# A change to a kernel

A Trainium2 kernel in Tile for eight cores. Each change is traced through the code before it is run; then its result is given, and at the end why.

## The inputs

From the reference program:

~~~python
kernel_name = 'mk_conv_seq_d1_conv_nchw256_4e88a3'
~~~

The reference program's inputs, by name, type and shape, before any split over the cores:

~~~text
x: bfloat16 [32, 256, 80, 80]
L0_conv_w1: bfloat16 [128, 256]
L0_conv_bn1_g: bfloat16 [128]
L0_conv_bn1_b: bfloat16 [128]
L0_conv_bn1_m: bfloat16 [128]
L0_conv_bn1_v: bfloat16 [128]
L0_conv_router_w: bfloat16 [4, 128]
L0_conv_router_b: bfloat16 [4]
L0_conv_ew: bfloat16 [4, 128, 128, 3, 3]
L0_conv_ebn_g: bfloat16 [4, 128]
L0_conv_ebn_b: bfloat16 [4, 128]
L0_conv_ebn_m: bfloat16 [4, 128]
L0_conv_ebn_v: bfloat16 [4, 128]
L0_conv_w3: bfloat16 [256, 128]
L0_conv_bn3_g: bfloat16 [256]
L0_conv_bn3_b: bfloat16 [256]
L0_conv_bn3_m: bfloat16 [256]
L0_conv_bn3_v: bfloat16 [256]
~~~

## The kernel

This version passes the check below.

~~~python
from concourse import bass, mybir
from concourse.libnrt import PhysicalAddress, get_dma_mask_from_physical, logical_to_physical_core_id
from concourse.masks import make_identity
BF = mybir.dt.bfloat16
F32 = mybir.dt.float32
ALU = mybir.AluOpType
ACTF = mybir.ActivationFunctionType
AX = mybir.AxisListType
NB = 4
T = 800
H2 = 400
TT = 100
NT = T // TT
NX = 10
ND = 6
NR = 12
UNITS = 33
AL = 2
E = 4
EPS = 0.001
P0 = "L0_conv_"
def input_shard_spec():
    return {}
def _pa(logical):
    return PhysicalAddress.from_phys(logical_to_physical_core_id(logical, 0))
def kernel(tc, ins, outs):
    nc = tc.nc
    out = outs[0]
    POOL = mybir.EngineType.Pool
    pid = nc.partition_id()
    is0 = pid == 0
    not0 = pid != 0
    oo = out[:].rearrange("b (h c) y x -> b c h (y x)", h=2)
    xx = ins["x"][:].rearrange("b (h c) y x -> b c h (y x)", h=2)
    with (
        tc.sbuf_pool(name="const", bufs=1) as cp,
        tc.sbuf_pool(name="slots", bufs=1) as sp,
        tc.sbuf_pool(name="xin", bufs=3) as xp,
        tc.sbuf_pool(name="work", bufs=2) as wp,
        tc.sbuf_pool(name="yes", bufs=5) as yp,
        tc.sbuf_pool(name="fin", bufs=3) as fp,
        tc.sbuf_pool(name="route", bufs=2) as rp,
        tc.psum_pool(name="mm", bufs=4) as pp,
    ):
        x0 = [sp.tile([128, 2 * H2], BF, name=f"x0{i}") for i in range(2)]
        xring = [sp.tile([128, 2 * T], BF, name=f"xr{i}") for i in range(NX)]
        slots = [sp.tile([128, 7, 2 * T], BF, name=f"slot{i}") for i in range(NB)]
        ident = cp.tile([128, 128], BF, name="ident")
        pls, xgs, xhs, xis, parts, wds, yes, prs, pos, sos, fins = {}, {}, {}, {}, {}, {}, {}, {}, {}, {}, {}
        def place(u, r):
            return (0, r * T + u * H2, H2) if u < 2 else (u - 1, r * T, T)
        def ntok(u):
            return H2 if u < 2 else T
        def xtile(u):
            return x0[u][:] if u < 2 else xring[u % NX][:]
        def hv(ap, n):
            return ap[:, :2 * n].rearrange("p (h t) -> p h t", h=2)
        def jv(ap, n):
            return ap[:, :n].rearrange("p (j t) -> p j t", t=H2)
        def conv(u):
            n = ntok(u)
            nj = n // H2
            xt = hv(xtile(u), n)
            ps = pp.tile([128, 2, 512], F32, name="ps", tag="mm")
            for k in range(2):
                for j in range(nj):
                    nc.tensor.matmul(ps[:, j, :H2], lhsT=w1T[:, k, :], rhs=xt[:, k, j * H2:(j + 1) * H2], start=(k == 0), stop=(k == 1))
            xis[u] = xi = fp.tile([128, T], BF, name="xi")
            nc.scalar.activation(out=jv(xi, n), in_=ps[:, :nj, :H2], func=ACTF.Silu, scale=sc[:, 0:1], bias=sh[:, 0:1])
        def route_l(u):
            xi = xis[u]
            nt = ntok(u) // TT
            pl = pp.tile([128, NT, E], F32, name="pl", tag="mm")
            for t in range(nt):
                nc.tensor.matmul(pl[:TT, t, :], lhsT=xi[:, t * TT:(t + 1) * TT], rhs=rwT[:], start=True, stop=True)
            def small(name, *shape):
                return rp.tile([128, NT, *shape], F32, name=name)[:TT, :nt]
            L = small("L", E)
            if u > 1:
                nc.vector.tensor_tensor(out=L, in0=pl[:TT, :nt], in1=rbt[:TT, :nt], op=ALU.add)
            else:
                pls[u] = pl
            parts[u] = L, small("rank", E), small("mask", E), small("ml", E), rp.tile([128, NT], F32, name="s2")[:TT, :nt], small("d", E), small("gt", E, E), small("eq", E, E)
        def add_bias(u):
            nt = ntok(u) // TT
            nc.vector.tensor_tensor(out=parts[u][0], in0=pls[u][:TT, :nt], in1=rbt[:TT, :nt], op=ALU.add)
        def route_steps(u):
            L, rank, mask, ml, s2, d, gt, eq = parts[u]
            nt = ntok(u) // TT
            v = nc.vector
            lj = L.unsqueeze(2).to_broadcast([TT, nt, E, E])
            le = L.unsqueeze(3).to_broadcast([TT, nt, E, E])
            return [
                lambda: v.tensor_tensor(out=eq, in0=lj, in1=le, op=ALU.is_equal),
                lambda: v.tensor_tensor(out=gt, in0=lj, in1=le, op=ALU.is_gt),
                lambda: v.tensor_tensor(out=eq, in0=eq, in1=tri[:TT, :nt], op=ALU.mult),
                lambda: v.tensor_tensor(out=gt, in0=gt, in1=eq, op=ALU.add),
                lambda: v.tensor_reduce(out=rank, in_=gt, axis=AX.X, op=ALU.add),
                lambda: v.tensor_scalar(out=mask, in0=rank, scalar1=1.5, scalar2=None, op0=ALU.is_lt),
                lambda: v.tensor_tensor(out=ml, in0=mask, in1=L, op=ALU.mult),
                lambda: v.tensor_reduce(out=s2, in_=ml, axis=AX.X, op=ALU.add),
                lambda: v.scalar_tensor_tensor(out=d, in0=s2.unsqueeze(2).to_broadcast([TT, nt, E]), scalar=-0.5, in1=L, op0=ALU.mult, op1=ALU.add),
            ]
        def run(steps):
            for f in steps:
                f()
        def route_t(u):
            L, rank, mask, ml, s2, d, gt, eq = parts[u]
            nt = ntok(u) // TT
            nc.scalar.activation(out=d, in_=d, func=ACTF.Tanh)
            wds[u] = wd = rp.tile([128, NT, E], BF, name="wd")
            nc.vector.scalar_tensor_tensor(out=wd[:TT, :nt], in0=d, scalar=1.0, in1=mask, op0=ALU.add, op1=ALU.mult)
        def expert(u, e):
            xi, n = xis[u], ntok(u)
            nj = n // H2
            pe_ = pp.tile([128, 2, 512], F32, name="pe_", tag="mm")
            for j in range(nj):
                nc.tensor.matmul(pe_[:, j, :H2], lhsT=ewT[:, e, :], rhs=xi[:, j * H2:(j + 1) * H2], start=True, stop=True)
            yes[u, e] = ye = yp.tile([128, T], BF, name="ye")
            nc.scalar.activation(out=jv(ye, n), in_=pe_[:, :nj, :H2], func=ACTF.Silu, scale=sc[:, 1 + e:2 + e], bias=sh[:, 1 + e:2 + e])
        def weigh(u, e):
            if e == 0:
                prs[u] = wp.tile([128, E, T], BF, name="pr")
            wd, ye, pr, n = wds[u], yes[u, e], prs[u], ntok(u)
            pb = pp.tile([128, 2, 512], F32, name="pb", tag="mm")
            for t in range(n // TT):
                j, q = divmod(t, NT // 2)
                nc.tensor.matmul(pb[:, j, q * TT:(q + 1) * TT], lhsT=wd[:TT, t, e:e + 1].to_broadcast([TT, 128]), rhs=ident[:TT, :TT], start=True, stop=True)
            nc.vector.tensor_tensor(out=jv(pr[:, e, :], n), in0=pb[:, :n // H2, :H2], in1=jv(ye, n), op=ALU.mult)
            if e == 1 and u > 1:
                nc.vector.tensor_tensor(out=pr[:, 0, :n], in0=pr[:, 0, :n], in1=pr[:, 1, :n], op=ALU.add)
        def proj(u, e, halves=(0, 1)):
            if e == 1 and u > 1:
                return
            pr = prs[u]
            for h in halves:
                if e == 0 and u < 2:
                    po = pp.tile([128, 2, 512], F32, name="po", tag="mm") if h == 0 else po
                    pos[u, h] = po[:, h:h + 1]
                elif e == 0:
                    pos[u, h] = pp.tile([128, 2, 512], F32, name="po", tag="mm")
                for j in range(ntok(u) // H2):
                    nc.tensor.matmul(pos[u, h][:, j, :H2], lhsT=w3T[:, h, :], rhs=pr[:, e, j * H2:(j + 1) * H2], start=(e == 0), stop=(e == E - 1))
        def last_act(u, halves=(0, 1)):
            n = ntok(u)
            for h in halves:
                sos[u, h] = so = wp.tile([128, T], BF, name="so")
                nc.scalar.activation(out=jv(so, n), in_=pos[u, h][:, :n // H2, :H2], func=ACTF.Silu, scale=sc[:, 5 + h:6 + h], bias=sh[:, 5 + h:6 + h])
        def add_steps(u):
            n = ntok(u)
            fins[u] = fp.tile([128, 2 * T], BF, name="fin")
            fin, xt = hv(fins[u], n), hv(xtile(u), n)
            return [
                lambda: nc.vector.tensor_tensor(out=fin[:, 0, :], in0=sos[u, 0][:, :n], in1=xt[:, 0, :], op=ALU.add),
                lambda: nc.vector.tensor_tensor(out=fin[:, 1, :], in0=sos[u, 1][:, :n], in1=xt[:, 1, :], op=ALU.add),
            ]
        def xsrc(u, r):
            b, c, n = place(u, r)
            return xx[b][:, :, c:c + n]
        def helper(u):
            return 2 + u % 6
        def helper1(u):
            return 2 + (u + 3) % 6
        def senders(u):
            h = helper(u + 3) if u + 3 in range(NR, UNITS) else 7
            return [q for q in (1, 2, 4, 5, 7, 3, 6) if q != h] + [h]
        def send(u):
            s = u % NB
            n = ntok(u)
            slot, fin = slots[s], fins[u]
            late, helped = range(ND, UNITS), range(NR, UNITS)
            lx, sx = u + 6, u + 4
            if lx in helped:
                xgs[lx] = xp.tile([128, 2 * T], BF, name="xg")
            if lx in late:
                xhs[lx] = xp.tile([128, 2 * T], BF, name="xh")
            for arm in tc.SwitchCoreId([POOL], n=128):
                r = arm.logical % 8
                base = arm.logical - r
                me = int(arm)
                if r == 0:
                    if u % 2 == 0 and NB <= u + AL < UNITS:
                        z = (u + AL) % NB
                        done = u + AL - NB
                        free = 0xFFFF
                        peers = []
                        for q in (4, 5, 6, 7, 1, 2, 3):
                            to = _pa(base + q)
                            bit = 1 << ((get_dma_mask_from_physical(me, to.phys) & free).bit_length() - 1)
                            free &= ~bit
                            peers.append((to, bit))
                        to, bit = peers[0]
                        cc.remote_sem_update(ack[z], pid=to.pnc, routing_id=to.rid, dma_engine_mask=bit, release=[slots[z][:], slots[z + 1][:]] + [xtile(k) for k in (done, done + 1) if k >= 2])
                        cc.remote_dma_fused([
                            bass.RemoteDMATransfer(dma_engine_mask=bit, srcs=[], dsts=[bass.Dst(None, rid=to.rid, pnc=to.pnc, write_sem=ack[z].sem)])
                            for to, bit in peers[1:]
                        ])
                    total = {q: bin(get_dma_mask_from_physical(_pa(base + q).phys, me)).count("1") for q in range(1, 8)}
                    for q in senders(u):
                        cc.wait_inc(recv[s * 7 + q - 1], total[q], acquire=[slot[:, q - 1:q, :2 * n]])
                    if sx in helped:
                        cc.wait_inc(xrecv[sx % NX], total[helper(sx)], acquire=[xtile(sx)])
                else:
                    to = _pa(base)
                    mask = get_dma_mask_from_physical(me, to.phys)
                    if u >= NB and u % 2 == 0:
                        cc.wait_inc(ack[s], 1, block_collective=True)
                    cc.remote_dma(slot[:, r - 1, :2 * n], fin[:, :2 * n], remote_sem=recv[s * 7 + r - 1], pid=to.pnc, routing_id=to.rid, dma_engine_mask=mask)
                    if sx in helped and r == helper(sx):
                        cc.remote_dma(xtile(sx), xgs[sx][:], remote_sem=xrecv[sx % NX], pid=to.pnc, routing_id=to.rid, dma_engine_mask=mask)
                    if sx in late and r == helper1(sx):
                        to1 = _pa(base + 1)
                        cc.remote_dma(xtile(sx), xhs[sx][:], remote_sem=xrecv[sx % NX], pid=to1.pnc, routing_id=to1.rid, dma_engine_mask=get_dma_mask_from_physical(me, to1.phys))
                    if sx in late and r == 1:
                        cc.wait_inc(xrecv[sx % NX], bin(get_dma_mask_from_physical(_pa(base + helper1(sx)).phys, me)).count("1"), acquire=[xtile(sx)])
                    if lx in late and r != 1:
                        nc.gpsimd.dma_start(out=hv(xtile(lx), T), in_=xsrc(lx, r))
                        if lx in helped and r == helper(lx):
                            nc.gpsimd.dma_start(out=hv(xgs[lx], T), in_=xsrc(lx, 0))
                        if r == helper1(lx):
                            nc.gpsimd.dma_start(out=hv(xhs[lx], T), in_=xsrc(lx, 1))
            for r in [0] + senders(u):
                b, c, n = place(u, r)
                src = hv(fin[:] if r == 0 else slot[:, r - 1], n)
                nc.sync.dma_start(out=oo[b][:, :, c:c + n], in_=src, cond=is0)
        with tc.collective(replica_groups=[list(range(8))], shared_outs=[s[:] for s in slots] + [x[:] for x in xring], sems=8 * NB + NX) as cc:
            recv, ack, xrecv = cc.sems[:7 * NB], cc.sems[7 * NB:8 * NB], cc.sems[8 * NB:]
            def load(u):
                b, c, n = place(u, 0)
                nc.sync.dma_start(out=hv(xtile(u), n), in_=xx[b][:, :, bass.ds(pid * T + c, n)])
            w1r = cp.tile([128, 256], BF, name="w1r")
            vec1v = cp.tile([1, 128], BF, name="vec1v")
            vec1 = cp.tile([3, 128], BF, name="vec1")
            vecev = cp.tile([4, 128], BF, name="vecev")
            vece = cp.tile([12, 128], BF, name="vece")
            vec3 = cp.tile([8, 128], BF, name="vec3")
            rwr = cp.tile([4, 128], BF, name="rwr")
            rbb = cp.tile([128, E], BF, name="rbb")
            ewr = cp.tile([128, E, 1152], BF, name="ewr")
            w3r = cp.tile([128, 2, 128], BF, name="w3r")
            w1T = cp.tile([128, 2, 128], BF, name="w1T")
            rwT = cp.tile([128, E], BF, name="rwT")
            ewT = cp.tile([128, E, 128], BF, name="ewT")
            w3T = cp.tile([128, 2, 128], BF, name="w3T")
            vt = cp.tile([128, 28], F32, name="vt")
            sc = cp.tile([128, 7], F32, name="sc")
            sh = cp.tile([128, 7], F32, name="sh")
            var = cp.tile([128, 7], F32, name="var")
            half = cp.tile([128, 7], F32, name="half")
            rbt = cp.tile([128, NT, E], F32, name="rbt")
            tri = cp.tile([128, NT, E, E], F32, name="tri")
            warm = cp.tile([128, 1], F32, name="warm")
            def load0(u):
                nc.sync.dma_start(out=hv(xtile(u), T), in_=xsrc(u, 0), cond=is0)
            def tr(dst, src, n, m, act=False):
                ps = pp.tile([128, 128], BF, name="tps", tag="mm")
                nc.tensor.transpose(ps[:m, :n], src, ident[:n, :n])
                if act:
                    nc.scalar.copy(dst, ps[:m, :n])
                else:
                    nc.vector.tensor_copy(dst, ps[:m, :n])
            def tr2(dst, src, act=True):
                ps = pp.tile([128, 2, 128], BF, name="tps2", tag="mm")
                for i in range(2):
                    nc.tensor.transpose(ps[:, i, :], src[i], ident[:])
                if act:
                    nc.scalar.copy(dst, ps[:])
                else:
                    nc.vector.tensor_copy(dst, ps[:])
            def tr_ew(e):
                tr(ewT[:, e, :], ewr[:, e, :].rearrange("o (c k) -> o c k", k=9)[:, :, 4], 128, 128, act=True)
            def scales_a(o, n, base):
                s = slice(o, o + n)
                nc.vector.tensor_scalar(out=var[:, s], in0=vt[:, base + 3 * n:base + 4 * n], scalar1=EPS, scalar2=None, op0=ALU.add)
                nc.gpsimd.tensor_tensor(out=var[:, s], in0=var[:, s], in1=half[:, s], op=ALU.pow)
            def scale_steps(o, n, base):
                s = slice(o, o + n)
                v = nc.vector
                return [
                    lambda: v.tensor_tensor(out=sc[:, s], in0=var[:, s], in1=vt[:, base:base + n], op=ALU.mult),
                    lambda: v.tensor_tensor(out=sh[:, s], in0=sc[:, s], in1=vt[:, base + 2 * n:base + 3 * n], op=ALU.mult),
                    lambda: v.tensor_tensor(out=sh[:, s], in0=vt[:, base + n:base + 2 * n], in1=sh[:, s], op=ALU.subtract),
                ]
            def spin(k):
                ps = pp.tile([128, 128], F32, name="spin", tag="mm")
                for _ in range(k):
                    nc.tensor.matmul(ps[:], lhsT=ident[:], rhs=ident[:], start=True, stop=True)
            ew = ins[P0 + "ew"][:]
            def load_ew(e):
                nc.sync.dma_start(out=ewr[:, e], in_=ew[e].rearrange("o c a b -> o (c a b)"))
            with tc.manual_schedule():
                row = lambda n: ins[P0 + n][:].unsqueeze(0)
                nc.scalar.dma_start(out=vec1v[:], in_=row("bn1_v"))
                nc.scalar.dma_start(out=w1r[:], in_=ins[P0 + "w1"][:])
                nc.scalar.dma_start(out=vec1[0:1, :], in_=row("bn1_g"))
                load(0)
                nc.sync.dma_start(out=vec1[2:3, :], in_=row("bn1_m"))
                nc.sync.dma_start(out=vec1[1:2, :], in_=row("bn1_b"))
                make_identity(nc, ident[:])
                nc.gpsimd.dma_start(out=rwr[:], in_=ins[P0 + "router_w"][:])
                nc.gpsimd.dma_start(out=rbb[:], in_=ins[P0 + "router_b"][:].unsqueeze(0).to_broadcast([128, E]))
                nc.sync.dma_start(out=vecev[:], in_=ins[P0 + "ebn_v"][:])
                for eng, i, n in ((nc.sync, 0, "ebn_g"), (nc.gpsimd, 2, "ebn_m"), (nc.gpsimd, 1, "ebn_b")):
                    eng.dma_start(out=vece[4 * i:4 * i + 4, :], in_=ins[P0 + n][:])
                nc.vector.memset(warm[:], 0.0)
                nc.scalar.activation(out=warm[:], in_=warm[:], func=ACTF.Silu)
                load_ew(0)
                load(1)
                load_ew(1)
                load_ew(2)
                load_ew(3)
                for i, n in enumerate(("bn3_g", "bn3_b", "bn3_m", "bn3_v")):
                    nc.sync.dma_start(out=vec3[2 * i:2 * i + 2, :], in_=ins[P0 + n][:].rearrange("(h c) -> h c", h=2))
                nc.sync.dma_start(out=w3r[:], in_=ins[P0 + "w3"][:].rearrange("(h o) c -> o h c", h=2))
                for u in range(2, ND):
                    load(u)
                for u in range(ND, ND + 2):
                    load0(u)
                nc.vector.memset(half[:], -0.5)
                nc.vector.memset(tri[:], 0.0)
                for e in range(1, E):
                    nc.vector.memset(tri[:, :, e, 0:e], 1.0)
                spin(6)
                tr(vt[:, 3:4], vec1v[:], 1, 128)
                scales_a(0, 1, 0)
                spin(3)
                tr2(w1T[:], [w1r[:, k * 128:(k + 1) * 128] for k in range(2)])
                spin(9)
                tr(vt[:, 0:3], vec1[:], 3, 128)
                run(scale_steps(0, 1, 0))
                conv(0)
                tr(rwT[:], rwr[:], 4, 128)
                nc.vector.tensor_copy(rbt[:], rbb[:].unsqueeze(1).to_broadcast([128, NT, E]))
                tr(vt[:, 16:20], vecev[:], 4, 128)
                scales_a(1, 4, 4)
                spin(9)
                route_l(0)
                add_bias(0)
                a, b = route_steps(0), scale_steps(1, 4, 4)
                tr_ew(0)
                run(a[:1])
                tr(vt[:, 4:16], vece[:], 12, 128)
                spin(2)
                run([b[0], a[1], b[1], a[2], b[2]] + a[3:7])
                conv(1)
                expert(0, 0)
                spin(5)
                tr_ew(1)
                spin(5)
                route_l(1)
                add_bias(1)
                c = route_steps(1)
                run([a[7], c[0], a[8], c[1]])
                tr_ew(2)
                spin(4)
                route_t(0)
                expert(0, 1)
                tr(vt[:, 20:28], vec3[:], 8, 128)
                run([c[2]])
                scales_a(5, 2, 20)
                run([c[3]])
                expert(0, 2)
                tr_ew(3)
                spin(4)
                weigh(0, 0)
                run([c[4]])
                weigh(0, 1)
                tr2(w3T[:], [w3r[:, h, :] for h in range(2)])
                run([c[5]])
                expert(0, 3)
                b = scale_steps(5, 2, 20)
                weigh(0, 2)
                run([c[6], b[0]])
                proj(0, 0)
                weigh(0, 3)
                expert(1, 0)
                run([c[7], b[1], c[8], b[2], lambda: nc.vector.tensor_scalar(out=sc[:, 5:7], in0=sc[:, 5:7], scalar1=0.5, scalar2=None, op0=ALU.mult)])
                proj(0, 1)
                proj(0, 2)
                proj(0, 3)
                last_act(0, (0,))
                a = add_steps(0)
                run(a[:1])
                route_t(1)
                last_act(0, (1,))
                run(a[1:])
                conv(2)
                expert(1, 1)
                weigh(1, 0)
                for arm in tc.SwitchCoreId([POOL], n=128):
                    if arm.logical % 8 == 0:
                        cc.wait_entry_barrier(synchronizes=[k[:] for k in slots])
                send(0)
                load0(ND + 2)
                weigh(1, 1)
                expert(1, 2)
                expert(1, 3)
                weigh(1, 2)
                weigh(1, 3)
                route_l(2)
                c, b = route_steps(2), add_steps(1)
                run(c)
                expert(2, 0)
                for e in range(E):
                    proj(1, e)
                last_act(1, (0,))
                run(b[:1])
                route_t(2)
                last_act(1, (1,))
                expert(2, 1)
                conv(3)
                run(b[1:])
                send(1)
                load0(ND + 3)
                load0(ND + 4)
                load0(ND + 5)
                weigh(2, 0)
                expert(2, 2)
                weigh(2, 1)
                expert(2, 3)
                weigh(2, 2)
                weigh(2, 3)
                route_l(3)
                c = route_steps(3)
                proj(2, 0, (0,))
                proj(2, 2, (0,))
                expert(3, 0)
                proj(2, 3, (0,))
                for e in range(E):
                    proj(2, e, (1,))
                run(c)
                last_act(2, (0,))
                b = add_steps(2)
                run(b[:1])
                route_t(3)
                last_act(2, (1,))
                run(b[1:])
                send(2)
                expert(3, 1)
                conv(4)
                weigh(3, 0)
                weigh(3, 1)
                expert(3, 2)
                expert(3, 3)
                weigh(3, 2)
                weigh(3, 3)
                route_l(4)
                c = route_steps(4)
                expert(4, 0)
                for h in range(2):
                    for e in range(E):
                        proj(3, e, (h,))
                run(c)
                last_act(3, (0,))
                b = add_steps(3)
                route_t(4)
                run(b[:1])
                last_act(3, (1,))
                expert(4, 1)
                run(b[1:])
                send(3)
                conv(5)
                weigh(4, 0)
                weigh(4, 1)
                expert(4, 2)
                weigh(4, 2)
                expert(4, 3)
                route_l(5)
                a = route_steps(5)
                conv(6)
                weigh(4, 3)
                expert(5, 0)
                for h in range(2):
                    for e in range(E):
                        proj(4, e, (h,))
                run(a)
                last_act(4)
                b = add_steps(4)
                run(b[:1])
                route_t(5)
                run(b[1:])
                send(4)
                expert(5, 1)
                weigh(5, 0)
            with tc.manual_schedule(engines={mybir.EngineType.PE, mybir.EngineType.Activation, mybir.EngineType.DVE}):
                for u in range(5, UNITS):
                    more = u + 1 < UNITS
                    if u > 5:
                        weigh(u, 0)
                        run(add_steps(u - 1))
                        send(u - 1)
                        expert(u, 1)
                    if more:
                        route_l(u + 1)
                        a = route_steps(u + 1)
                    weigh(u, 1)
                    expert(u, 2)
                    weigh(u, 2)
                    if more:
                        run(a[:5])
                    expert(u, 3)
                    if u + 2 < UNITS:
                        conv(u + 2)
                    proj(u, 0)
                    weigh(u, 3)
                    if more:
                        expert(u + 1, 0)
                    proj(u, 2)
                    proj(u, 3)
                    if more:
                        run(a[5:])
                        route_t(u + 1)
                    last_act(u)
                run(add_steps(UNITS - 1))
                send(UNITS - 1)
~~~

## The check

Each version is built for the chip and then run in the instruction-level simulator with its race detector on. The run must end, and the outputs must be finite and agree with the reference within bounds. A version can fail by a data race, a semaphore race, a deadlock, NaN or inf, wrong values, a read of memory that it has not written, or a refusal by the build. The simulator fills memory that was never written with NaN and refuses most reads of bytes that still belong to an earlier tile. Tile gives a tile its slot at its first write; tiles of one tag take their slots in the order in which the code first writes them, while other ready work may be reordered; a deadlock over slots is found when the kernel is built.

## Change 1, to the kernel above

~~~diff
--- before.py
+++ after.py
@@ -205,12 +205,12 @@
                     mask = get_dma_mask_from_physical(me, to.phys)
                     if u >= NB and u % 2 == 0:
                         cc.wait_inc(ack[s], 1, block_collective=True)
-                    cc.remote_dma(slot[:, r - 1, :2 * n], fin[:, :2 * n], remote_sem=recv[s * 7 + r - 1], pid=to.pnc, routing_id=to.rid, dma_engine_mask=mask)
+                    cc.remote_dma(slot[:, r - 1, :2 * n], fin[:, :2 * n], remote_sem=recv[s * 7 + r - 1], pid=to.pnc, routing_id=to.rid, dma_engine_mask=mask, local_sem=sent[u % 3])
                     if sx in helped and r == helper(sx):
-                        cc.remote_dma(xtile(sx), xgs[sx][:], remote_sem=xrecv[sx % NX], pid=to.pnc, routing_id=to.rid, dma_engine_mask=mask)
+                        cc.remote_dma(xtile(sx), xgs[sx][:], remote_sem=xrecv[sx % NX], pid=to.pnc, routing_id=to.rid, dma_engine_mask=mask, local_sem=sent[3])
                     if sx in late and r == helper1(sx):
                         to1 = _pa(base + 1)
-                        cc.remote_dma(xtile(sx), xhs[sx][:], remote_sem=xrecv[sx % NX], pid=to1.pnc, routing_id=to1.rid, dma_engine_mask=get_dma_mask_from_physical(me, to1.phys))
+                        cc.remote_dma(xtile(sx), xhs[sx][:], remote_sem=xrecv[sx % NX], pid=to1.pnc, routing_id=to1.rid, dma_engine_mask=get_dma_mask_from_physical(me, to1.phys), local_sem=sent[4])
                     if sx in late and r == 1:
                         cc.wait_inc(xrecv[sx % NX], bin(get_dma_mask_from_physical(_pa(base + helper1(sx)).phys, me)).count("1"), acquire=[xtile(sx)])
                     if lx in late and r != 1:
@@ -219,12 +219,21 @@
                             nc.gpsimd.dma_start(out=hv(xgs[lx], T), in_=xsrc(lx, 0))
                         if r == helper1(lx):
                             nc.gpsimd.dma_start(out=hv(xhs[lx], T), in_=xsrc(lx, 1))
+                    k = bin(mask).count("1")
+                    for v in [u - 2] + ([u - 1, u] if u == UNITS - 1 else []):
+                        if v >= 0:
+                            cc.wait_inc(sent[v % 3], k, acquire_for_writing=[fins[v][:]], block_collective=True)
+                    if sx - 2 in helped and r == helper(sx - 2):
+                        cc.wait_inc(sent[3], k, acquire_for_writing=[xgs[sx - 2][:]], block_collective=True)
+                    if sx - 2 in late and u >= 2 and r == helper1(sx - 2):
+                        k1 = bin(get_dma_mask_from_physical(me, _pa(base + 1).phys)).count("1")
+                        cc.wait_inc(sent[4], k1, acquire_for_writing=[xhs[sx - 2][:]], block_collective=True)
             for r in [0] + senders(u):
                 b, c, n = place(u, r)
                 src = hv(fin[:] if r == 0 else slot[:, r - 1], n)
                 nc.sync.dma_start(out=oo[b][:, :, c:c + n], in_=src, cond=is0)
-        with tc.collective(replica_groups=[list(range(8))], shared_outs=[s[:] for s in slots] + [x[:] for x in xring], sems=8 * NB + NX) as cc:
-            recv, ack, xrecv = cc.sems[:7 * NB], cc.sems[7 * NB:8 * NB], cc.sems[8 * NB:]
+        with tc.collective(replica_groups=[list(range(8))], shared_outs=[s[:] for s in slots] + [x[:] for x in xring], sems=8 * NB + NX + 5) as cc:
+            recv, ack, xrecv, sent = cc.sems[:7 * NB], cc.sems[7 * NB:8 * NB], cc.sems[8 * NB:8 * NB + NX], cc.sems[8 * NB + NX:]
             def load(u):
                 b, c, n = place(u, 0)
                 nc.sync.dma_start(out=hv(xtile(u), n), in_=xx[b][:, :, bass.ds(pid * T + c, n)])
~~~

### Trace

1. The diff, in order.
 - The fin `cc.remote_dma` gains `local_sem=sent[u % 3]`.
 - The xg remote DMA gains `local_sem=sent[3]`, and the xh one gains `local_sem=sent[4]`.
 - At the end of the `r != 0` arm, new Pool waits are added: `sent[v % 3]` for v = u-2 (plus u-1 and u at the last unit) on `fins[v]`, `sent[3]` on `xgs[sx - 2]`, and `sent[4]` on `xhs[sx - 2]`.
 - `sems` grows by 5, and `cc.sems` is sliced into four lists.
 - No pool changes: `xin` stays at bufs=3 (tags xg and xh), and `fin` stays at bufs=3.

2. Semaphore slicing. `sems=8 * NB + NX + 5` is 32+10+5 = 47. `recv` is 0..27, `ack` 28..31, `xrecv` 32..41 and `sent` 42..46. Previously `xrecv` was the open tail of length 10, and it is now cut at 42. The five new entries are indexed 0..4. The overview gives 256 semaphores per core, so 47 fits on that count; how many the collective may take is not printed. The slicing is closed by `cc.sems[8 * NB:8 * NB + NX]`.

3. New names. `mask` is bound in the else branch before `k = bin(mask).count("1")`, and the new waits are in that same branch. `k` inside the r == 0 list comprehension has its own scope. `fins[v]` with v = u-2 is guarded by `v >= 0`. `xgs[sx - 2]` and `xhs[sx - 2]` use index u+2. Those keys were set in send(u-4), and the first in range are 12 at u=10 (set at u=6) and 6 at u=4 (set at u=0). All exist.

4. Can increments of two fins meet one wait on `sent`? Send(0) increments sent[0], send(1) sent[1], send(2) sent[2]; send(2) then waits sent[0] for k. Send(3) reuses sent[0], issued after that wait on the same Pool queue. Middle trip u=17: it increments sent[2] and waits v=15, sent[0]; the next sent[0] increment is at u=18. Last trip u=32: it waits 30, 31, 32, which are sent[0], sent[1], sent[2]. At most three are in flight on three semaphores. The DMA page warns against two in-flight DMAs sharing a semaphore, and here each has its own. Core 0 neither sends nor waits. Whether the local count equals the number of mask bits is not printed; the remote waits count masks in the same manner.

5. Do two xg or xh transfers on one core share sent[3] or sent[4]? `helper1(u)` is 2 + (u+3)%6, so core 5 handles units 6, 12, 18 and so on. For unit 6 it sends at u=2 and waits at u=4; for unit 12 it sends at u=8. One is in flight per core. `helper` has the same period. Count for xh: k1 uses the mask toward base+1, matching the transfer's mask. The last waits fall at u=30 (unit 32), so nothing is left over.

6. Is the fin slot still available in time? Tag `fin` has three slots. fin(0) is written before send(0), and its last accessor is now the wait in send(2), `acquire_for_writing=[fins[v][:]]`. The fourth fin tile, fin(3), is first written by `b = add_steps(3)` followed by `run(b[:1])`, after send(2) in the code. In the loop, `run(add_steps(u - 1))` precedes `send(u - 1)`, so fin(u+3) follows send(u+2). Three slots suffice exactly. The DVE write waits for Pool to leave send(2), and send(2) needs nothing from fin(3).

7. The same question for xh, tag `xh`, three slots. Writes come from `nc.gpsimd.dma_start(out=hv(xhs[lx], T), ...)` with lx = u+6:
 - send(0) writes xhs[6].
 - send(1) writes xhs[7].
 - send(2) writes xhs[8], and its remote DMA reads xhs[6] (sx=6).
 - send(3) writes xhs[9] and its remote DMA reads xhs[7]. Its new wait tests sx-2 = 5, which is not in `late`.
 - send(4) has sx-2 = 6, and only here does the wait name `xhs[6][:]`.
 Before the change the last accessor of xhs[6] was in send(2), so the fourth tile in send(3) could take its slot. Now an accessor of xhs[6] lies in send(4).

8. Can xhs[9] get a slot in send(3)? The three slots belong to 6, 7 and 8. A tile's release depends on all its accessors, and xhs[6] has one in send(4). Xhs[7] has its own in send(5) and xhs[8] in send(6). So no slot is free until Pool has run the wait of send(4). That wait stands on Pool after the whole switch of send(3), which contains the first write of xhs[9]. Sends 0 to 4 are inside `with tc.manual_schedule():` with no engine list, so the order as written holds for Pool too. Send(3) needs send(4), and send(4) comes after send(3): a cycle.

9. Does the split over cores break the cycle? On the machine, core 5 alone touches xhs[6], and xhs[9] belongs to core 2 (2 + 12%6), so bytes on one core would not clash. Slots, however, are given in the one traced program: the tile is created outside the switch, and `xp` has `bufs=3` for all arms. No line gives each arm its own slots. The cycle stays.

10. Might the acquiring wait not count as an accessor? It is handed the tile's access pattern, as the other waits are handed theirs to establish order, and its purpose is to order later writers behind it. If it did not count, xhs[9] would reuse bytes touched by other cores only, and core 5's next xh is unit 12, written at send(6) after its wait at send(4). That would leave no race, so the builder's handling of this wait is the one point of doubt.

11. The xg tag repeats the fault. xgs[12] is written in send(6), sent in send(8) and waited in send(10), while the fourth tile, xgs[15], is first written in send(9). Pool is not manual there, but its switches share collective semaphores and tiles, and the xh cycle comes first.

12. Cross-core blocking by the fin waits: send(2) waits for send(0)'s transfer, which goes into slots already opened by the entry barrier and needs no acknowledgement. For u >= 4, the wait on u-2 follows an acknowledged transfer. No cross-core cycle appears.

13. Weighing. The fin tracking and the semaphore counts hold up. The xh lifetime grows from sends u..u+2 to u..u+4, while the tag keeps three slots and a fourth tile is first written in send(u+3). That is certain on every schedule of the manual part, and it is met while slots are allocated at build. The forecast is a deadlock over slots, with a pass as the alternative if the acquiring wait does not extend the tile's life.

Verdict before the run: it deadlocks (chance of passing: 22 in 100).

### Result

The version deadlocked.

~~~text
concourse.bass_interp.DeadlockException: Deadlock detected!
Tile xh_2017 (needed by I-2018, BassTileSwitchBlock from kernel.py::177) is waiting for a slot of tag 'xh' (without tag= or offset=, a tile's tag is its name) of pool 'xin' (bufs=3); all of that tag's slots are held by xh_1370, xh_477, xh_913.
Tile fin_2623 (needed by I-2624, InstTensorTensor from kernel.py::154) is waiting for a slot of tag 'fin' (without tag= or offset=, a tile's tag is its name) of pool 'fin' (bufs=3); all of that tag's slots are held by fin_1362, fin_2004, fin_868.
If the tiles on a line above must be live at the same time, raise bufs= for their tag or give some of them another tag.
Core 0, ins I-2500, InstDMACopy from kernel.py::234 deadlocked waiting for instruction I-2489, InstRemoteWaitInc from kernel.py::200 to complete in instruction I-2500
Core 0, ins I-2500, InstDMACopy from kernel.py::234 deadlocked waiting for instruction I-2272, InstRemoteWaitInc from kernel.py::200 to complete in instruction I-2500
Core 0, ins I-2500, InstDMACopy from kernel.py:
~~~

## Trying a fix

Step 8 found it: xh_2017 is the tile of unit 9; xh_477, xh_913 and xh_1370 are those of units 6 to 8. The fin line follows: fin_2623 (unit 4) needs fin_868 (unit 1), whose wait ends the blocked send(3). Step 11 names the xg twin, mended too.

~~~diff
--- before.py
+++ after.py
@@ -224,9 +224,9 @@
                         if v >= 0:
                             cc.wait_inc(sent[v % 3], k, acquire_for_writing=[fins[v][:]], block_collective=True)
-                    if sx - 2 in helped and r == helper(sx - 2):
-                        cc.wait_inc(sent[3], k, acquire_for_writing=[xgs[sx - 2][:]], block_collective=True)
-                    if sx - 2 in late and u >= 2 and r == helper1(sx - 2):
+                    if sx in helped and r == helper(sx):
+                        cc.wait_inc(sent[3], k, acquire_for_writing=[xgs[sx][:]], block_collective=True)
+                    if sx in late and r == helper1(sx):
                         k1 = bin(get_dma_mask_from_physical(me, _pa(base + 1).phys)).count("1")
-                        cc.wait_inc(sent[4], k1, acquire_for_writing=[xhs[sx - 2][:]], block_collective=True)
+                        cc.wait_inc(sent[4], k1, acquire_for_writing=[xhs[sx][:]], block_collective=True)
             for r in [0] + senders(u):
                 b, c, n = place(u, r)
~~~

Each xg or xh wait now stands in the send that issues its transfer, so the tile ends in send(u+2) and three slots serve send(u+3), with no SBUF added. The wait holds Pool only for a transfer already issued, so no cross-core cycle is seen. The remaining risk is a fault that the build deadlock hid: the local counts against the mask bits, or the race detector's view of the reused semaphores. Chance of passing: 71 in 100.

The patched version passed the check.

The run confirms that all waits for the `xg` and `xh` transfers fit three slots when each stands in its transfer's send; the patched version was not run on a chip. The patch cures the fault for the check and gives up the two sends between a transfer and its Pool wait. The `xg` hunk was not tested alone, so its need is not proven. Another place is `bufs` of `xin`, if SBUF has room.

## Why change 1 failed

The rule comes from the code's pool sizes, Tile's slot rule and the message: a tile keeps its slot until its last accessor, and a wait that names the tile counts as one. Before the change the last accessor was the remote DMA in `send(u+2)`, counted from the first write in `send(u)`. That is one send before the fourth first write, so three slots were enough. The change put the `xh` wait in `send(u+4)`, behind that fourth write in `send(u+3)` on the same Pool queue, so no slot could come free for it.

On a chip. The build stops while the instructions are being ordered, so no program exists and nothing reaches a chip.

The trace in hindsight. The forecast was right, and steps 7 and 8 decided it by the real cause.

Step 12 is false in "For u >= 4, the wait on u-2 follows an acknowledged transfer". At u=4 and u=5 the waited transfers are 2 and 3, sent before any `ack` wait, since that needs `u >= NB`. The statement holds from u=6.

Step 10's doubt is settled: the message shows the tiles still held, so the acquiring wait counts as an accessor. Step 9's reading of one slot set for all arms agrees with it. Step 4 left the local count open; the patched version keeps `k` and `k1` on all the new waits and passes, so the check accepts them. Step 11's second fault, on `xg`, did not show in the message, and the patched version moves that wait too.

To carry over. When a change adds a later accessor of a rotating tile, such as a wait that names it, recount from that tile's first write to its new last accessor against `bufs`. Check whether that last accessor must follow the first write of the tile that needs the freed slot, by the order of a queue or by a chain of dependencies.
